# A change to a kernel

A Trainium2 kernel in raw Bass. Each change is traced through the code before it is run; then its result is given, and at the end why.

## The inputs

From the reference program:

~~~python
kernel_name = 'mk_gnn_resnorm_d4_gnn_r16_336a2b'
~~~

The reference program's inputs, by name, type and shape:

~~~text
x: float32 [6250, 64]
src: int32 [206250]
dst: int32 [206250]
edge_attr_64: float32 [206250, 64]
L0_gnn_W1: float32 [64, 64]
L0_gnn_b1: float32 [64]
L0_gnn_W2: float32 [64, 64]
L0_gnn_b2: float32 [64]
L1_gnn_We1: float32 [192, 128]
L1_gnn_be1: float32 [128]
L1_gnn_We2: float32 [128, 64]
L1_gnn_be2: float32 [64]
L1_gnn_Wn1: float32 [128, 128]
L1_gnn_bn1: float32 [128]
L1_gnn_Wn2: float32 [128, 64]
L1_gnn_bn2: float32 [64]
L2_gnn_W_key: float32 [64, 64]
L2_gnn_b_key: float32 [64]
L2_gnn_W_query: float32 [64, 64]
L2_gnn_b_query: float32 [64]
L2_gnn_W_value: float32 [64, 64]
L2_gnn_b_value: float32 [64]
L2_gnn_W_skip: float32 [64, 64]
L2_gnn_b_skip: float32 [64]
~~~

## The kernel

This version passes the check below. Parts that the changes do not touch are left out, as marked.

~~~python
import concourse.bass as bass
from concourse import mybir
from contextlib import ExitStack
N = 6250
E = 206250
D = 64
H = 128
P = 128
NB = -(-N // P)
NP = NB * P
FULL = N // NB
REST = N - FULL * NB
GROUP = 7
STEPS = NB // GROUP
EP = 125
# ... lines 16 to 20 left out
CH = 7
# ... lines 22 to 24 left out
def build(nc, x, src, dst, feat, W1, b1, W2, b2, We1, be1, We2, be2, Wn1, bn1, Wn2, bn2,
# ... lines 26 to 35 left out
    with ctx:
        def sb(name, shape, dt=f32):
            return ctx.enter_context(nc.sbuf_tensor(name, shape, dt))
        def sem(name):
            return ctx.enter_context(nc.semaphore(name))
# ... lines 41 to 49 left out
        slot_rows = nc.dram_tensor("slot_rows", (NB, 2 * NB, P), bf16, kind="Internal").ap()
        arena = sb("arena", [P, ARENA // 4])
        taken = {}
        def carve(kb, n, dt=f32, parts=P):
            a = int(kb * 256)
            size = {f32: 4, i32: 4, bf16: 2}[dt] * n
            b = a + -(-size // 4)
# ... lines 57 to 63 stand in the diff
        TB = carve(101, NB * (D + 1))
        SK = sb("SK", [P, NB, D])
        st = sb("st", [P, 8, NB])
        SUM, VAR, BDEG, DDEG, BINV, DINV, SCL, TMP = range(8)
# ... lines 68 to 88 stand in the diff
        scol = sb("scol", [EP, 1])
        slot = sb("slot", [EP, 1])
        sidx = sb("sidx", [EP, 1], i32)
        rowid = sb("rowid", [EP, 1])
        dup = sb("dup", [EP, 2])
# ... lines 94 to 116 left out
        vmark = sb("vmark", [1, 1])
# ... lines 118 to 167 left out
        half_of = [0, 1, 0, 1, 0, 1, 1]
        place_of = [4, 0, 5, 1, 6, 2, 3]
# ... lines 170 to 176 stand in the diff
        tab_ready = sem("tab_ready")
# ... lines 178 to 188 stand in the diff
        out_stored = sem("out_stored")
        const_ready = sem("const_ready")
# ... lines 191 to 254 left out
        eq_made = sem("eq_made")
        tot_made = sem("tot_made")
# ... lines 257 to 263 stand in the diff
        ftT_kept = sem("ftT_kept")
        fe_made = sem("fe_made")
# ... lines 266 to 294 stand in the diff
        GB = NB * NC
        GENERAL = [k for k in range(7) if k not in FAST] or list(range(7))
        OWN_STEPS = [4, 4, 4, 4, 7, 5, 4]
        TILES = {k: ET * sum(j < k for j in GENERAL) for k in range(7)}
        DONE = {k: sum(j < k for j in GENERAL) + 1 for k in range(7)}
# ... lines 300 to 304 left out
        def blocks(eng, body):
# ... lines 306 to 308 left out
            with eng.Fori(2, NB // 2 + 1) as i:
                body(i * 2 - 1, 1)
                body(i * 2, 0)
        @block.sync
# ... lines 313 to 339 stand in the diff
                first = sp.value_load(start_i[0:1, bass.ds(w, 1)], min_val=0, max_val=E - WE)
                sp.dma_start(srcw[:, bass.ds(w * WT, WT)], src[bass.ds(first, WE)].rearrange("(p t) -> p t", p=P))\
                    .then_inc(window_in, 16)
                sp.dma_start(dstw[:, bass.ds(w * WT, WT)], dst[bass.ds(first, WE)].rearrange("(p t) -> p t", p=P))\
# ... lines 344 to 348 left out
            sp.wait_ge(tab_ready, 1)
            sp.dma_start(nodes(tab[0]), TB).then_inc(tab_stored[0], 16)
# ... lines 351 to 353 left out
            def store_counts(w):
                for c in range(NC):
                    at = slice(c * CH * P, (c + 1) * CH * P)
                    sp.wait_ge(ct_kept, w * NC + (c + 1))
                    sp.dma_start(cnt_t[bass.ds(w, 1), :, at].rearrange("a p n -> p (a n)"), ct_c[c]).then_inc(cnt_stored[c], 16)
                    sp.wait_ge(cs_kept, w * NC + (c + 1))
                    sp.dma_start(cnt_s[bass.ds(w, 1), :, at].rearrange("a p n -> p (a n)"), cs_c[c]).then_inc(cnt_stored[c], 16)
# ... lines 361 to 389 left out
            def slots(k):
# ... lines 391 to 399 left out
                def load(w):
                    for c in range(NC):
                        if not isinstance(w, int):
                            sp.wait_ge(pre_made, w * NC + (m * GB + c + 1 - NC))
                        for kk, to in ((0, selS[c]), (1, selT[c])):
                            row = slot_rows[bass.ds(w, 1), kk * NB + c * CH:kk * NB + (c + 1) * CH, :]
                            sp.dma_start(to, row.rearrange("a k s -> a (k s)").to_broadcast((P, CH * P))).then_inc(slot_in[c], 16)
# ... lines 407 to 410 left out
                def store(w):
                    sp.wait_ge(zb_kept, w + (m * NB + 1))
                    sp.dma_start(acc[k][bass.ds(w * P, P), :], ystage[:, 0:w_]).then_inc(y_stored, 16)
# ... lines 414 to 419 left out
                sp.dma_start(AG[:, 0:NB * w_], nodes(acc[k][0:NP, :])).then_inc(agg_in[k], 16)
            def general(k):
                w = W_TAB[k]
# ... lines 423 to 431 stand in the diff
                        sp.wait_ge(tile_done, t + (TILES[4] + DONE[4]))
                        sp.dma_start(ft[:, :], ftv[:, bass.ts(t, 1), :].rearrange("p a f -> p (a f)")).then_inc(ft_in, 16)
                sp.wait_ge(added[k], 16 * ET)
                sp.dma_start(AG[:, 0:NB * w], nodes(acc[k][0:NP, :])).then_inc(agg_in[k], 16)
            for k in range(7):
                w = W_TAB[k]
                if k > 0:
                    sp.wait_ge(tab_ready, k + 1)
                if k == 0:
                    pass
                elif k < 2:
                    sp.dma_start(nodes(tab[k]), TB).then_inc(tab_stored[k], 16)
                elif k == 4:
                    sp.dma_start(nodes(tab[4]), NW[:, :, :].rearrange("p b f -> p (b f)")).then_inc(tab_stored[k], 16)
                    sp.dma_start(nodes(tab_src[4]), NV[:, :, :].rearrange("p b f -> p (b f)")).then_inc(tab_stored[k], 16)
                elif k == 5:
                    sp.dma_start(tab[5].rearrange("(p b) f -> p b f", p=P), NW[:, :, 0:D]).then_inc(tab_stored[k], 16)
                    sp.dma_start(nodes(tab_src[5]), NV[:, :, :].rearrange("p b f -> p (b f)")).then_inc(tab_stored[k], 16)
                else:
                    sp.dma_start(tab[k].rearrange("(p b) f -> p b f", p=P), NW[:, :, 0:D]).then_inc(tab_stored[k], 16)
# ... lines 452 to 454 left out
                    with sp.If(1 - fast):
                        general(k)
# ... lines 457 to 470 stand in the diff
            pool.memset(epsc[:, 0:1], EPS).then_inc(pool_const, 1)
            pool.memset(epsc[:, 1:2], DEG_EPS).then_inc(pool_const, 1)
            pool.wait_ge(pool_const, 4)
            pool.affine_select(out=ident[:, :], in_=ident[:, :], compare_op=ALU.not_equal, fill=1.0,
                               base=0, pattern=[[-1, P]], channel_multiplier=1).then_inc(pool_const, 1)
            pool.affine_select(out=lower[:, :], in_=lower[:, :], compare_op=ALU.is_ge, fill=1.0,
                               base=0, pattern=[[1, P]], channel_multiplier=-1).then_inc(pool_const, 1)
            pool.iota(rowid[:, :], pattern=[[0, 1]], base=NP, channel_multiplier=1,
                      allow_small_or_imprecise_dtypes=True).then_inc(pool_const, 1)
            def general(k):
# ... lines 481 to 487 stand in the diff
                    pool.nop(nofuse=True)
                    if k in (4, 5):
# ... lines 490 to 496 left out
                    pool.indirect_dma_start(acc[k], bass.IndirectOffsetOnAxis(ap=sidx[:, 0:1].bitcast(u32), axis=0),
                                            tot[:, 0:w], None, compute_op=ALU.add).then_inc(added[k], 16)
# ... lines 499 to 566 left out
        @block.tensor
        def _(pe):
# ... lines 569 to 603 stand in the diff
                    pe.wait_ge(cols, t + (TILES[k] + 1))
                    nc.tensor.matmul(PS[0:EP, 0:EP], scol[:, 0:1].to_broadcast((EP, EP)), ident[0:EP, 0:EP],
                                     start=True, stop=True).then_inc(sT_made, 1)
                    if k == 4:
# ... lines 608 to 611 left out
                        nc.tensor.matmul(PS[0:EP, 1536:1536 + H], ftT[:, :], we1[:, 0, :], start=True, stop=True)\
                            .then_inc(fe_made, 1)
                    pe.wait_ge(eq_made, t + (TILES[k] + 1))
                    nc.tensor.matmul(PS[0:EP, 512:512 + w], eq[:, :], msg[:, 0:w], start=True, stop=True)\
# ... lines 616 to 621 stand in the diff
                    pe.wait_ge(oh_made, w + 1)
                    for t in range(WT):
                        last = nc.tensor.matmul(PS[:, 512:512 + NB], upperb[:, :],
                                                ohx3[:, :, 1 + t:2 + t].rearrange("p b a -> p (b a)"),
                                                start=t == 0, stop=t == WT - 1)
                    last.then_inc(before_made, 1)
                    pe.wait_ge(ohr_made, w + 1)
                    for t in range(WT):
                        last = nc.tensor.matmul(PS[:, 1024:1024 + 2 * NB], ohr[:, t * P:(t + 1) * P],
                                                wpay[:, t * 2 * NB:(t + 1) * 2 * NB], start=t == 0, stop=t == WT - 1)
                    last.then_inc(slots_made, 1)
# ... lines 633 to 636 left out
            def make_counts():
                def body(w):
                    for c in range(NC):
# ... lines 640 to 647 left out
                        for j in range(CH):
# ... lines 649 to 651 left out
                            last = nc.tensor.matmul(PS[:, at + 1024 + j * P:at + 1024 + (j + 1) * P], ohs_c[c][:, cut],
# ... lines 653 to 657 left out
            def product(k):
# ... lines 659 to 662 left out
                def by_target(w):
                    m = sum(BY_DST[j] for j in PRODUCTS[:n])
                    for c in range(NC):
# ... lines 666 to 669 left out
                        for j in range(CH):
                            for s in range(3):
                                b = c * CH + j
                                last = nc.tensor.matmul(PS[:, half * 512:half * 512 + w_], cring[c][:, j * P:(j + 1) * P],
# ... lines 674 to 677 left out
                def by_source(w, first):
                    for c in range(NC):
                        pe.wait_ge(ring_in[c], 16 * w + 16 * (n * NB + 1))
                        for j in range(CH):
                            for s in range(3):
                                last = nc.tensor.matmul(PS[:, c * 512 + j * w_:c * 512 + (j + 1) * w_], cring[c][:, j * P:(j + 1) * P],
# ... lines 684 to 694 left out
            def slots(k):
# ... lines 696 to 698 left out
                def transpose_features(w, c, odd):
# ... lines 700 to 705 left out
                    for n, j in enumerate(PAIRS):
                        last = nc.tensor.transpose(PS[:, at + n * P:at + (n + 1) * P], fslot[c][:, j * D:(j + 2) * D], ident[:, :])
                    last.then_inc(fT_made, 1)
                def meet(w, c, odd):
# ... lines 710 to 716 left out
                    for j in range(CH):
                        cut = slice(j * P, (j + 1) * P)
                        b = c * CH + j
                        to = at + (place_of[j] if k == 4 else j) * P
                        for s in range(3):
                            last = nc.tensor.matmul(PS[:, to:to + P], selS[c][:, cut],
                                                    qsplit[:, (b * 3 + s) * H:(b * 3 + s + 1) * H],
                                                    start=s == 0 and (k != 4 or j < 2), stop=False, skip_group_check=True)
                        for s in range(3):
                            last = nc.tensor.matmul(PS[:, to:to + w_], selT[c][:, cut],
                                                    dsplit[:, bass.ds(w * (3 * w_) + s * w_, w_)],
                                                    start=False, stop=k != 4 and s == 2, skip_group_check=True)
                    if k == 4:
                        for j in range(CH):
                            to = at + place_of[j] * P
                            rows = slice(half_of[j] * D, (half_of[j] + 1) * D)
                            last = nc.tensor.matmul(PS[:, to:to + P], fT[i][rows, pair_of[j] * P:(pair_of[j] + 1) * P],
                                                    wtwo[rows, :], start=False, stop=True, skip_group_check=True)
                    last.then_inc(pre_made, 1)
                def add_up(w, c, odd):
# ... lines 737 to 740 left out
                    for j in range(CH):
                        for s in range(3):
                            last = nc.tensor.matmul(PS[:, 3072 + half * 512:3072 + half * 512 + w_], sumT[c][:, j * P:(j + 1) * P],
# ... lines 744 to 746 left out
                    last.then_inc(agg_made, 1)
# ... lines 748 to 761 left out
            def fast_or_general(k):
                with pe.If(fast):
# ... lines 764 to 804 stand in the diff
                    .then_inc(std_out, 1)
            def gates():
                with act.Fori(0, ET) as t:
# ... lines 808 to 926 left out
            linear("l0a")
            fast_or_general(2)
# ... lines 929 to 943 stand in the diff
            nc.scalar.activation(st[:, TMP, :], st[:, SUM, :], ACT.Sqrt, bias=epsc[:, 1:2]).then_inc(std_out, 1)
# ... lines 945 to 947 left out
        def _(dve):
            done = [0]
            def step(ins):
                done[0] += 1
                ins.then_inc(dve_step, 1)
# ... lines 953 to 987 stand in the diff
                step(V.tensor_tensor(NV[:, :, 0:D], XR[:, :, :], XR[:, :, :], ALU.mult))
# ... lines 989 to 995 stand in the diff
                step(V.tensor_scalar(st[:, to, :], st[:, of, :], 0.0, None, ALU.is_gt))
                step(V.tensor_tensor(st[:, to, :], st[:, to, :], st[:, TMP, :], ALU.mult))
            def edge_pass(k):
# ... lines 999 to 1005 stand in the diff
                        n[0] += 1
# ... lines 1007 to 1012 left out
                    V.tensor_scalar(slot[:, :], scol[:, :], -1.0, rowid[:, :], ALU.mult, ALU.add).then_inc(cols, 1)
# ... lines 1014 to 1017 left out
                    if k == 4:
                        dve.wait_ge(ftT_made, t + 1)
                        V.tensor_copy(ftT[:, :], PS[0:D, 1024:1024 + EP]).then_inc(ftT_kept, 1)
# ... lines 1021 to 1048 left out
            def place_edges():
                dve.wait_ge(const_ready, 13)
                dve.wait_ge(window_in, 32 * NB)
                TS, STT, TT = V.tensor_scalar, V.scalar_tensor_tensor, V.tensor_tensor
# ... lines 1053 to 1078 left out
                def body(w):
# ... lines 1080 to 1098 left out
                    for t in range(WT):
                        last = TS(ohr[:, t * P:(t + 1) * P], iota1[:, :], rank[:, t:t + 1], None, ALU.is_equal)
# ... lines 1101 to 1114 left out
            def make_counts():
                def body(w):
                    for c in range(NC):
                        if not isinstance(w, int):
                            dve.wait_ge(cnt_made, w * NC + (c + 1 - NC))
                        for k, to in ((0, ohs_c[c]), (1, oht_c[c])):
                            last = V.tensor_tensor(
# ... lines 1122 to 1131 left out
            def product(k):
# ... lines 1133 to 1155 left out
                else:
                    dve.wait_ge(ring_used, (n + 1) * NB * NC)
                    for c in range(NC):
                        last = V.tensor_copy(AG[:, c * CH * w_:(c + 1) * CH * w_], PS[:, c * 512:c * 512 + CH * w_])
# ... lines 1160 to 1240 left out
            TB3 = TB.rearrange("p (b f) -> p b f", b=NB)
            def sums(w):
                return AG[:, 0:NB * w].rearrange("p (b f) -> p b f", b=NB)
# ... lines 1244 to 1251 stand in the diff
            fast = dve.value_load(flag_i[0:1, 0:1], min_val=0, max_val=1)
            fast_or_general(0)
            step(V.tensor_copy(st[:, BDEG, :], sums(D + 1)[:, :, D:D + 1].rearrange("p b a -> p (b a)")))
            inverse(BINV, BDEG)
            dve.wait_ge(tab_stored[0], 16)
            step(V.memset(TB3[:, :, D:D + 1], 1.0))
            V.tensor_tensor(TB3[:, :, 0:D], sums(D + 1)[:, :, 0:D], per_node(BINV, D), ALU.mult).then_inc(tab_ready, 1)
# ... lines 1259 to 1297 stand in the diff
            step(V.reciprocal(st[:, DINV, :], st[:, DINV, :]))
            V.tensor_tensor(st[:, SUM, :], st[:, DDEG, :], st[:, DINV, :], ALU.mult).then_inc(std_in, 1)
            root()
            step(V.reciprocal(st[:, SCL, :], st[:, TMP, :]))
            step(V.tensor_tensor(SK[:, :, :], XR[:, :, :], per_node(SCL, D), ALU.mult))
            V.tensor_copy(NW[:, :, 0:D], SK[:, :, :]).then_inc(tab_ready, 1)
            step(V.tensor_tensor(st[:, SCL, :], st[:, SCL, :], st[:, DINV, :], ALU.mult))
            fast_or_general(6)
# ... lines 1306 to 1312 stand in the diff
        'L2_gnn_W_key', 'L2_gnn_b_key', 'L2_gnn_W_query', 'L2_gnn_b_query', 'L2_gnn_W_value', 'L2_gnn_b_value',
        'L2_gnn_W_skip', 'L2_gnn_b_skip']
_OUTS = [((N, D), 'float32')]
def kernel(**inputs):
# ... lines 1317 to 1321 left out
    arrays, args = {}, []
    for name in _INS:
        a = _np.ascontiguousarray(inputs[name])
        arrays[f"in_{name}_dram"] = a
        args.append(nc.dram_tensor(f"in_{name}_dram", a.shape, _mybir.dt.from_np(a.dtype), kind="ExternalInput").ap())
    for i, (shape, dtype) in enumerate(_OUTS):
        dt = _mybir.dt.from_np(_np.dtype(dtype))
        args.append(nc.dram_tensor(f"out_{i}_dram", shape, dt, kind="ExternalOutput").ap())
# ... lines 1330 to 1332 left out
~~~

## The check

Each version is built for the chip and then run in the instruction-level simulator with its race detector on. The run must end, and the outputs must be finite and agree with the reference within bounds. A version can fail by a data race, a semaphore race, a deadlock, NaN or inf, wrong values, a read of memory that it has not written, or a refusal by the build. The simulator fills memory that was never written with NaN and refuses most reads of bytes that still belong to an earlier tile.

## Change 1, to the kernel above

~~~diff
--- before.py
+++ after.py
@@ -57,7 +57,8 @@
             assert b * 4 <= ARENA, (kb, n)
             v = arena[0:parts, a:b]
             return v if dt is f32 else v.bitcast(dt)[:, 0:n]
-        XR = sb("XR", [P, NB, D])
+        XA = sb("XA", [P, NB, D + 2])
+        XR = XA[:, :, 0:D]
         AG = carve(26, NB * H)
         NW = carve(51, NB * H).rearrange("p (b f) -> p b f", b=NB)
         NV = carve(76, NB * H).rearrange("p (b f) -> p b f", b=NB)
@@ -68,21 +69,24 @@
         ident = sb("ident", [P, P])
         lower = sb("lower", [P, P])
         ones_row = sb("ones_row", [1, P])
-        w1 = sb("w1", [D, D])
-        w2 = sb("w2", [D, D])
+        w1x = sb("w1x", [D + 1, D])
+        w2x = sb("w2x", [D + 1, D])
+        wpq = sb("wpq", [D + 1, 2 * H])
+        wkq = sb("wkq", [D + 1, 2 * H])
+        wn1a = sb("wn1a", [D, H])
+        wn1x = sb("wn1x", [D + 2, H])
+        be2c = sb("be2c", [D, D + 2])
+        we2T = sb("we2T", [D, H])
+        wfold = sb("wfold", [H, H])
+        bn2b = sb("bn2b", [P, D])
         we1 = sb("we1", [D, 3, H])
         we2 = sb("we2", [H, D])
         wtwo = sb("wtwo", [P, H])
-        wn1 = sb("wn1", [D, 2, H])
         wn2 = sb("wn2", [H, D])
-        wks = sb("wks", [D, H])
-        wqv = sb("wqv", [D, H])
-        brow = sb("brow", [1, 8, H])
-        B1, B2, BE1, BN1, BN2, BKS, BQV = range(7)
-        be2b = sb("be2b", [P, D])
         epsc = sb("epsc", [P, 2])
-        xG = carve(114, 2 * GROUP * H).rearrange("p (a n) -> p a n", a=2)
-        xT = [carve(121 + 7 * i, 2 * GROUP * P).rearrange("p (a n) -> p a n", a=2) for i in range(2)]
+        XT = carve(114, NB * P)
+        AT = carve(76, NB * P)
+        h2T = carve(51, NB * P)
         isrc = carve(26, ET, i32, EP)
         idst = carve(33, ET, i32, EP)
         gcol = sb("gcol", [EP, 2], i32)
@@ -170,7 +174,7 @@
         PS = ctx.enter_context(nc.psum_tensor("PS", [P, 8 * 512], f32))
         weights_in = sem("weights_in")
         edges_in = sem("edges_in")
-        edges2_in = [sem(f"edges2_in{k}") for k in range(7)]
+        edges2_in = sem("edges2_in")
         x_in = sem("x_in")
         pool_const = sem("pool_const")
         dve_step = sem("dve_step")
@@ -178,11 +182,19 @@
         tab_stored = [sem(f"tab_stored{k}") for k in range(7)]
         agg_in = [sem(f"agg_in{k}") for k in range(7)]
         lin_in = sem("lin_in")
-        xG_in = sem("xG_in")
+        weights_clear = sem("weights_clear")
+        fold_made = sem("fold_made")
+        fold_kept = sem("fold_kept")
+        tb_ones = sem("tb_ones")
         xT_made = sem("xT_made")
         xT_copied = sem("xT_copied")
+        aT_made = sem("aT_made")
+        aT_copied = sem("aT_copied")
+        hid_made = sem("hid_made")
+        hid_kept = sem("hid_kept")
         lin_made = sem("lin_made")
         lin_kept = sem("lin_kept")
+        lin_kept_q = sem("lin_kept_q")
         std_in = sem("std_in")
         std_out = sem("std_out")
         out_ready = sem("out_ready")
@@ -257,7 +269,7 @@
         tot_ready = sem("tot_ready")
         added = [sem(f"added{k}") for k in range(7)]
         tile_done = sem("tile_done")
-        zeroed = [sem(f"zeroed{k}") for k in range(7)]
+        zeroed = sem("zeroed")
         vec = sem("vec")
         ft_in = sem("ft_in")
         ftT_made = sem("ftT_made")
@@ -266,29 +278,19 @@
         gate_in = sem("gate_in")
         gate_out = sem("gate_out")
         block = ctx.enter_context(nc.Block())
-        WEIGHTS = 16 * 22
-        LIN = {
-            "l0a": ([("NW", w1, D)], B1, D),
-            "l0b": ([("NW", w2, D)], B2, D),
-            "l1p": ([("XR", we1[:, 1, :], D)], BE1, H),
-            "l1q": ([("XR", we1[:, 2, :], D)], None, H),
-            "l1s": ([("AG", we2, H)], None, D),
-            "l1h": ([("NW", wn1[:, 0, :], D), ("XR", wn1[:, 1, :], D)], BN1, H),
-            "l1o": ([("NV", wn2, H)], BN2, D),
-            "l2k": ([("XR", wks, D)], BKS, H),
-            "l2q": ([("XR", wqv, D)], BQV, H),
-        }
-        ORDER = list(LIN)
-        arrays = {"NW": NW, "XR": XR, "NV": NV}
-        made = {}
-        count = 0
-        for name in ORDER:
-            made[name] = count
-            count += STEPS * len(LIN[name][0])
-        def columns(which, i, w):
-            if which == "AG":
-                return AG[:, bass.ds(i * (GROUP * H), GROUP * H)].rearrange("p (b f) -> p b f", b=GROUP)
-            return arrays[which][:, bass.ds(i * GROUP, GROUP), 0:w]
+        WEIGHTS = 16 * 25
+        LIN = ["l0a", "l0b", "l1pq", "l1h", "l2"]
+        UNITS = {"l0a": 7, "l0b": 7, "l1pq": 25, "l1h": 7, "l2": 25}
+        units_before = {name: sum(UNITS[j] for j in LIN[:n]) for n, name in enumerate(LIN)}
+        turns_before = {name: STEPS * n for n, name in enumerate(LIN)}
+        def unit_blocks(name, u):
+            n = -(-NB // UNITS[name])
+            return range(u * n, min(NB, u * n + n))
+        def units_of_step(name, i):
+            return [u for u in range(UNITS[name]) if unit_blocks(name, u)[-1] // GROUP == i]
+        CHUNKS = -(-NB // 4)
+        def chunk_nodes(c):
+            return slice(c * 4 * P, min(NB, c * 4 + 4) * P)
         PRODUCTS = [0, 1, 2, 3, 6]
         SLOT_PASSES = [4, 5]
         FAST = list(range(7))
@@ -313,27 +315,33 @@
         def _(sp):
             n = 0
             with nc.allow_non_contiguous_dma(reason="small weights"):
-                for to, of in ((w1[:, :], W1), (w2[:, :], W2), (we1[:, :, :], We1.rearrange("(c d) h -> d c h", c=3)),
-                               (we2[:, :], We2), (wn1[:, :, :], Wn1.rearrange("(c d) h -> d c h", c=2)),
-                               (wn2[:, :], Wn2), (wks[:, 0:D], Wk), (wks[:, D:H], Ws),
-                               (wqv[:, 0:D], Wq), (wqv[:, D:H], Wv)):
+                for to, of in ((w1x[0:D, :], W1), (w2x[0:D, :], W2), (we1[:, :, :], We1.rearrange("(c d) h -> d c h", c=3)),
+                               (wpq[0:D, 0:H], We1[D:2 * D, :]), (wpq[0:D, H:2 * H], We1[2 * D:3 * D, :]),
+                               (we2[:, :], We2), (wn1a[:, :], Wn1[0:D, :]), (wn2[:, :], Wn2),
+                               (wkq[0:D, 0:D], Wk), (wkq[0:D, D:2 * D], Ws),
+                               (wkq[0:D, 2 * D:3 * D], Wq), (wkq[0:D, 3 * D:4 * D], Wv)):
                     sp.dma_start(to, of).then_inc(weights_in, 16)
                     n += 16
-                for row, c0, of in ((B1, 0, b1), (B2, 0, b2), (BE1, 0, be1), (BN1, 0, bn1), (BN2, 0, bn2),
-                                    (BKS, 0, bk), (BKS, D, bs), (BQV, 0, bq), (BQV, D, bv)):
-                    w = of.shape[0]
-                    sp.dma_start(brow[0:1, row, c0:c0 + w], of.rearrange("(a n) -> a n", a=1)).then_inc(weights_in, 16)
+                for to, of in ((w1x[D:D + 1, :], b1), (w2x[D:D + 1, :], b2), (wpq[D:D + 1, 0:H], be1),
+                               (wkq[D:D + 1, 0:D], bk), (wkq[D:D + 1, D:2 * D], bs),
+                               (wkq[D:D + 1, 2 * D:3 * D], bq), (wkq[D:D + 1, 3 * D:4 * D], bv)):
+                    sp.dma_start(to, of.rearrange("(a n) -> a n", a=1)).then_inc(weights_in, 16)
                     n += 16
-                sp.dma_start(be2b[:, :], be2.rearrange("(a n) -> a n", a=1).to_broadcast((P, D))).then_inc(weights_in, 16)
-                n += 16
+                sp.wait_ge(weights_clear, 3)
+                sp.dma_start(wn1x[0:D, :], Wn1[D:2 * D, :]).then_inc(weights_in, 16)
+                sp.dma_start(wn1x[D:D + 1, :], bn1.rearrange("(a n) -> a n", a=1)).then_inc(weights_in, 16)
+                sp.dma_start(be2c[:, D + 1:D + 2], be2.rearrange("(n a) -> n a", a=1)).then_inc(weights_in, 16)
+                n += 48
                 for h in range(2):
                     sp.dma_start(wtwo[h * D:(h + 1) * D, :], We1[0:D, :]).then_inc(weights_in, 16)
                     n += 16
-            assert n == WEIGHTS
+                sp.dma_start(bn2b[:, :], bn2.rearrange("(a n) -> a n", a=1).to_broadcast((P, D))).then_inc(weights_in, 16)
+                n += 16
+            assert n == WEIGHTS, n
             sp.dma_start(idst[:, :], dst.rearrange("(p t) -> p t", p=EP)).then_inc(edges_in, 16)
             sp.wait_ge(pool_const, 2)
-            sp.dma_start(XR[0:FULL, :, :], x[0:FULL * NB, :].rearrange("(p b) f -> p b f", p=FULL)).then_inc(x_in, 16)
-            sp.dma_start(XR[FULL:FULL + 1, 0:REST, :],
+            sp.dma_start(SK[0:FULL, :, :], x[0:FULL * NB, :].rearrange("(p b) f -> p b f", p=FULL)).then_inc(x_in, 16)
+            sp.dma_start(SK[FULL:FULL + 1, 0:REST, :],
                          x[FULL * NB:N, :].rearrange("(p b) f -> p b f", p=1)).then_inc(x_in, 16)
             sp.wait_ge(start_ready, 1)
             with sp.Fori(0, NB) as w:
@@ -423,9 +431,9 @@
                 sp.wait_ge(tab_stored[k], 32 if k in (4, 5) else 16)
                 z = acc[k].rearrange("(r p) f -> p r f", p=P)
                 sp.dma_start(z, zero[:, 0:w].rearrange("p (a w) -> p a w", a=1).to_broadcast((P, NB + 1, w)))\
-                    .then_inc(zeroed[k], 16)
-                sp.dma_start(isrc, src.rearrange("(p t) -> p t", p=EP)).then_inc(edges2_in[k], 16)
-                sp.dma_start(idst, dst.rearrange("(p t) -> p t", p=EP)).then_inc(edges2_in[k], 16)
+                    .then_inc(zeroed, 16)
+                sp.dma_start(isrc, src.rearrange("(p t) -> p t", p=EP)).then_inc(edges2_in, 16)
+                sp.dma_start(idst, dst.rearrange("(p t) -> p t", p=EP)).then_inc(edges2_in, 16)
                 if k == 4:
                     ftv = feat.rearrange("(p t) f -> p t f", p=EP)
                     with sp.Fori(0, ET) as t:
@@ -457,14 +465,19 @@
                 else:
                     general(k)
             sp.wait_ge(out_ready, 1)
-            sp.dma_start(out[0:FULL * NB, :].rearrange("(p b) f -> p b f", p=FULL), XR[0:FULL, :, :]).then_inc(out_stored, 16)
+            sp.dma_start(out[0:FULL * NB, :].rearrange("(p b) f -> p b f", p=FULL), SK[0:FULL, :, :]).then_inc(out_stored, 16)
             sp.dma_start(out[FULL * NB:N, :].rearrange("(p b) f -> p b f", p=1),
-                         XR[FULL:FULL + 1, 0:REST, :]).then_inc(out_stored, 16)
+                         SK[FULL:FULL + 1, 0:REST, :]).then_inc(out_stored, 16)
             sp.wait_ge(out_stored, 32)
         @block.gpsimd
         def _(pool):
+            pool.memset(wn1x[:, :], 0.0).then_inc(weights_clear, 1)
+            pool.wait_ge(weights_clear, 1)
+            pool.memset(wpq[D:D + 1, H:2 * H], 0.0).then_inc(weights_clear, 1)
+            pool.wait_ge(weights_clear, 2)
+            pool.memset(be2c[:, :], 0.0).then_inc(weights_clear, 1)
             pool.memset(zero[:, :], 0.0).then_inc(pool_const, 1)
-            pool.memset(XR[:, :, :], 0.0).then_inc(pool_const, 1)
+            pool.memset(SK[:, :, :], 0.0).then_inc(pool_const, 1)
             pool.memset(ident[:, :], 0.0).then_inc(pool_const, 1)
             pool.memset(lower[:, :], 0.0).then_inc(pool_const, 1)
             pool.memset(ones_row[:, :], 1.0).then_inc(pool_const, 1)
@@ -481,7 +494,7 @@
                 w = W_TAB[k]
                 pool.wait_ge(tab_stored[k], 32 if k in (4, 5) else 16)
                 idx = lambda c: bass.IndirectOffsetOnAxis(ap=gcol[:, c:c + 1].bitcast(u32), axis=0)
-                pool.wait_ge(zeroed[k], 16)
+                pool.wait_ge(zeroed, 16 * k + 16)
                 pool.memset(mark[:, k:k + 1], 0.0).then_inc(tile_done, 1)
                 with pool.Fori(0, ET) as t:
                     pool.wait_ge(cols, t + (TILES[k] + 1))
@@ -569,35 +582,81 @@
             pe.wait_ge(pool_const, 10)
             pe.wait_ge(const_ready, 12)
             pe.wait_ge(weights_in, WEIGHTS)
-            def linear(name):
-                terms, bias, wo = LIN[name]
-                at = ORDER.index(name)
-                def transposes(i):
-                    for a, (which, wt, wi) in enumerate(terms):
-                        pe.wait_ge(xT_copied, i * len(terms) + made[name] + a + 1)
-                        pe.wait_ge(xG_in, i * len(terms) + made[name] + a + 1)
-                        for j in range(GROUP):
-                            last = nc.tensor.matmul(PS[0:wi, a * 1024 + j * P:a * 1024 + (j + 1) * P],
-                                                    xG[:, a, j * wi:(j + 1) * wi], ident[:, :], start=True, stop=True)
-                        last.then_inc(xT_made, 1)
-                def products(i, odd):
-                    pe.wait_ge(xT_copied, i * len(terms) + (made[name] + len(terms) + 1))
-                    pe.wait_ge(lin_kept, i + (at * STEPS + 1))
+            def fold_weights():
+                nc.tensor.transpose(PS[0:D, 0:H], we2[:, :], ident[:, :]).then_inc(fold_made, 1)
+                pe.wait_ge(fold_kept, 1)
+                nc.tensor.matmul(PS[:, 512:512 + H], we2T[:, :], wn1a[:, :], start=True, stop=True)
+                nc.tensor.matmul(PS[0:D + 2, 1024:1024 + H], be2c[:, :], wn1a[:, :], start=True, stop=True).then_inc(fold_made, 1)
+            def turn(name, i, src, wi):
+                if i >= 2:
+                    pe.wait_ge(xT_copied, turns_before[name] + i - 1)
+                for j in range(GROUP):
+                    at = i % 2 * 1024 + j * P
+                    last = nc.tensor.transpose(PS[0:wi, at:at + P], src[:, i * GROUP + j, 0:wi], ident[:, :])
+                last.then_inc(xT_made, 1)
+            def linear(name, src, weight, wo):
+                pe.wait_ge(lin_in, LIN.index(name) + 1)
+                turn(name, 0, src, D + 1)
+                for i in range(STEPS):
+                    if i + 1 < STEPS:
+                        turn(name, i + 1, src, D + 1)
+                    pe.wait_ge(xT_copied, turns_before[name] + i + 1)
+                    for u in units_of_step(name, i):
+                        if u >= 4:
+                            pe.wait_ge(lin_kept, units_before[name] + u - 3)
+                            if wo == 2 * H:
+                                pe.wait_ge(lin_kept_q, (UNITS["l1pq"] if name == "l2" else 0) + u - 3)
+                        for j, b in enumerate(unit_blocks(name, u)):
+                            at = 2048 + u % 4 * 512 + j * wo
+                            last = nc.tensor.matmul(PS[:, at:at + wo], XT[0:D + 1, b * P:(b + 1) * P], weight[:, :],
+                                                    start=True, stop=True)
+                        last.then_inc(lin_made, 1)
+            def node_mlp():
+                name = "l1h"
+                AG3 = AG.rearrange("p (b f) -> p b f", b=NB)
+                pe.wait_ge(lin_in, LIN.index(name) + 1)
+                for i in range(STEPS):
+                    turn(name, i, XA, D + 2)
+                def turn_sums(i):
+                    if i < 2:
+                        pe.wait_ge(xT_copied, turns_before[name] + STEPS - 1 + i)
+                    else:
+                        pe.wait_ge(aT_copied, i - 1)
                     for j in range(GROUP):
-                        o = PS[:, 2048 + j * wo:2048 + (j + 1) * wo]
-                        for a, (which, wt, wi) in enumerate(terms):
-                            last = nc.tensor.matmul(o, xT[odd][0:wi, a, j * P:(j + 1) * P], wt[:, :],
-                                                    start=a == 0, stop=bias is None and a == len(terms) - 1)
-                        if bias is not None:
-                            last = nc.tensor.matmul(o, ones_row[0:1, :], brow[0:1, bias, 0:wo], start=False, stop=True)
+                        at = (i + 1) % 2 * 1024 + j * P
+                        last = nc.tensor.transpose(PS[:, at:at + P], AG3[:, i * GROUP + j, :], ident[:, :])
+                    last.then_inc(aT_made, 1)
+                def hidden(c):
+                    at = 2048 + c % 2 * 512
+                    cols_ = chunk_nodes(c)
+                    n = cols_.stop - cols_.start
+                    if c >= 2:
+                        pe.wait_ge(hid_kept, c - 1)
+                    nc.tensor.matmul(PS[:, at:at + n], wn1x[:, :], XT[0:D + 2, cols_], start=True, stop=False)
+                    pe.wait_ge(aT_copied, (cols_.stop // P - 1) // GROUP + 1)
+                    nc.tensor.matmul(PS[:, at:at + n], wfold[:, :], AT[:, cols_], start=False, stop=True).then_inc(hid_made, 1)
+                def outputs(u):
+                    blocks_ = unit_blocks(name, u)
+                    pe.wait_ge(hid_kept, blocks_[-1] // 4 + 1)
+                    if u >= 2:
+                        pe.wait_ge(lin_kept, units_before[name] + u - 1)
+                    for j, b in enumerate(blocks_):
+                        at = 3072 + u % 2 * 512 + j * D
+                        last = nc.tensor.matmul(PS[:, at:at + D], h2T[:, b * P:(b + 1) * P], wn2[:, :], start=True, stop=True)
                     last.then_inc(lin_made, 1)
-                transposes(0)
-                with pe.Fori(0, STEPS // 2) as i:
-                    transposes(i * 2 + 1)
-                    products(i * 2, 0)
-                    transposes(i * 2 + 2)
-                    products(i * 2 + 1, 1)
-                products(STEPS - 1, 0)
+                turn_sums(0)
+                sums_turned, put = 1, 0
+                for c in range(CHUNKS):
+                    while sums_turned < min(STEPS, (4 * c + 7) // GROUP + 1):
+                        turn_sums(sums_turned)
+                        sums_turned += 1
+                    hidden(c)
+                    while put < STEPS and unit_blocks(name, put)[-1] // 4 < c:
+                        outputs(put)
+                        put += 1
+                while put < STEPS:
+                    outputs(put)
+                    put += 1
             def edge_pass(k):
                 w = W_TAB[k]
                 with pe.Fori(0, ET) as t:
@@ -616,6 +675,7 @@
                         .then_inc(tot_made, 1)
             def place_edges():
                 pe.wait_ge(counted, 1)
+                pe.wait_ge(fold_kept, 3)
                 nc.tensor.matmul(PS[0:1, 0:NB], ones_col[0:EP, :], cnt[0:EP, :], start=True, stop=True).then_inc(start_made, 1)
                 ohx3 = ohx.rearrange("p (b t) -> p b t", b=NB)
                 with pe.Fori(0, NB) as w:
@@ -764,41 +824,51 @@
                     (slots if k in SLOT_PASSES else product)(k)
                 with pe.If(1 - fast):
                     edge_pass(k)
+            fold_weights()
             place_edges()
             make_counts()
             pe.wait_ge(flag_ready, 1)
             fast = pe.value_load(flag_i[0:1, 0:1], min_val=0, max_val=1)
             fast_or_general(0)
             fast_or_general(1)
-            linear("l0a")
+            linear("l0a", NW, w1x, D)
             fast_or_general(2)
             fast_or_general(3)
-            linear("l0b")
-            linear("l1p")
-            linear("l1q")
+            linear("l0b", NW, w2x, D)
+            linear("l1pq", XA, wpq, 2 * H)
             fast_or_general(4)
-            linear("l1s")
-            linear("l1h")
-            linear("l1o")
-            linear("l2k")
-            linear("l2q")
+            node_mlp()
+            linear("l2", XA, wkq, 2 * H)
             fast_or_general(5)
             fast_or_general(6)
         @block.scalar
         def _(act):
             act.wait_ge(pool_const, 7)
-            nc.scalar.activation(epsc[0:1, 0:1], epsc[0:1, 0:1], ACT.Copy).then_inc(xT_copied, 1)
-            def linear(name):
-                terms, bias, wo = LIN[name]
-                def copies(i, odd):
-                    for a, (which, wt, wi) in enumerate(terms):
-                        act.wait_ge(xT_made, i * len(terms) + (made[name] + a + 2))
-                        nc.scalar.activation(xT[odd][0:wi, a, :], PS[0:wi, a * 1024:a * 1024 + GROUP * P], ACT.Copy)\
-                            .then_inc(xT_copied, 1)
-                with act.Fori(0, STEPS // 2) as i:
-                    copies(i * 2, 0)
-                    copies(i * 2 + 1, 1)
-                copies(STEPS - 1, 0)
+            def copy_turned(name, i, wi):
+                act.wait_ge(xT_made, turns_before[name] + i + 1)
+                at = i % 2 * 1024
+                nc.scalar.activation(XT[0:wi, i * GROUP * P:(i + 1) * GROUP * P], PS[0:wi, at:at + GROUP * P], ACT.Copy)\
+                    .then_inc(xT_copied, 1)
+            def linear(name, to=None):
+                copy_turned(name, 0, D + 1)
+                for i in range(STEPS):
+                    if i + 1 < STEPS:
+                        copy_turned(name, i + 1, D + 1)
+                    if to is None:
+                        continue
+                    for u in units_of_step(name, i):
+                        bs_ = unit_blocks(name, u)
+                        act.wait_ge(lin_made, units_before[name] + u + 1)
+                        o = PS[:, 2048 + u % 4 * 512:2048 + u % 4 * 512 + len(bs_) * 2 * H].rearrange("p (b f) -> p b f", f=2 * H)
+                        nc.scalar.activation(to[:, bs_[0]:bs_[-1] + 1, :], o[:, :, H:2 * H], ACT.Copy).then_inc(lin_kept_q, 1)
+            def node_mlp():
+                for i in range(STEPS):
+                    copy_turned("l1h", i, D + 2)
+                for c in range(CHUNKS):
+                    cols_ = chunk_nodes(c)
+                    at = 2048 + c % 2 * 512
+                    act.wait_ge(hid_made, c + 1)
+                    nc.scalar.activation(h2T[:, cols_], PS[:, at:at + cols_.stop - cols_.start], ACT.Relu).then_inc(hid_kept, 1)
             def norm(n):
                 act.wait_ge(std_in, n + 1)
                 nc.scalar.activation(st[:, TMP, :], st[:, VAR, :], ACT.Sqrt, bias=epsc[:, 0:1], scale=1.0 / D)\
@@ -929,15 +999,11 @@
             fast_or_general(3)
             linear("l0b")
             norm(0)
-            linear("l1p")
-            linear("l1q")
+            linear("l1pq", NV)
             fast_or_general(4)
-            linear("l1s")
-            linear("l1h")
-            linear("l1o")
+            node_mlp()
             norm(1)
-            linear("l2k")
-            linear("l2q")
+            linear("l2", NV)
             fast_or_general(5)
             norm(2)
             act.wait_ge(std_in, 4)
@@ -953,35 +1019,36 @@
                 dve.wait_ge(dve_step, done[0])
             V = nc.vector
             step(V.memset(st[:, :, :], 0.0))
-            V.memset(gcol[:, :], 0).then_inc(xT_made, 1)
-            V.memset(TB, 1.0).then_inc(lin_kept, 1)
+            step(V.memset(gcol[:, :], 0))
+            step(V.memset(XA[:, :, D:D + 1], 1.0))
+            V.memset(TB, 1.0).then_inc(tb_ones, 1)
             def per_node(row, w):
                 return st[:, row, :].rearrange("p (b a) -> p b a", a=1).to_broadcast((P, NB, w))
-            def keep(name, to, relu=False):
-                terms, bias, wo = LIN[name]
-                at = ORDER.index(name)
-                def bring(i):
-                    for a, (which, wt, wi) in enumerate(terms):
-                        dve.wait_ge(xT_made, i * len(terms) + (made[name] + 1))
-                        V.tensor_copy(xG[:, a, 0:GROUP * wi].rearrange("p (b f) -> p b f", b=GROUP),
-                                      columns(which, i, wi)).then_inc(xG_in, 1)
-                def take(i):
-                    dve.wait_ge(lin_made, i + (at * STEPS + 1))
-                    o = PS[:, 2048:2048 + GROUP * wo].rearrange("p (b f) -> p b f", b=GROUP)
-                    t = to[:, bass.ds(i * GROUP, GROUP), 0:wo]
-                    V.tensor_scalar(t, o, 0.0 if relu else 1.0, None, ALU.max if relu else ALU.mult).then_inc(lin_kept, 1)
-                dve.wait_ge(lin_in, at + 1)
-                bring(0)
-                with dve.Fori(0, STEPS - 1) as i:
-                    bring(i + 1)
-                    take(i)
-                take(STEPS - 1)
-                dve.wait_ge(lin_kept, (at + 1) * STEPS + 1)
+            def units(name, f):
+                wo = 2 * H if UNITS[name] == 25 else D
+                for u in range(UNITS[name]):
+                    bs_ = unit_blocks(name, u)
+                    dve.wait_ge(lin_made, units_before[name] + u + 1)
+                    at = (3072 + u % 2 * 512) if name == "l1h" else (2048 + u % 4 * 512)
+                    o = PS[:, at:at + len(bs_) * wo].rearrange("p (b f) -> p b f", f=wo)
+                    f(slice(bs_[0], bs_[-1] + 1), o).then_inc(lin_kept, 1)
+                dve.wait_ge(lin_kept, units_before[name] + UNITS[name])
+            def copy_turned_sums():
+                for i in range(STEPS):
+                    dve.wait_ge(aT_made, i + 1)
+                    at = (i + 1) % 2 * 1024
+                    V.tensor_copy(AT[:, i * GROUP * P:(i + 1) * GROUP * P], PS[:, at:at + GROUP * P]).then_inc(aT_copied, 1)
+            def fold_weights():
+                dve.wait_ge(fold_made, 1)
+                V.tensor_copy(we2T[:, :], PS[0:D, 0:H]).then_inc(fold_kept, 1)
+                dve.wait_ge(fold_made, 2)
+                V.tensor_copy(wfold[:, :], PS[:, 512:512 + H]).then_inc(fold_kept, 1)
+                V.tensor_tensor(wn1x[:, :], wn1x[:, :], PS[0:D + 2, 1024:1024 + H], ALU.add).then_inc(fold_kept, 1)
             norms = [0]
             def root():
                 norms[0] += 1
                 dve.wait_ge(std_out, norms[0])
-            def layer_norm():
+            def layer_norm(to=None):
                 step(V.tensor_reduce(st[:, SUM, :], XR[:, :, :], AX.X, ALU.add))
                 step(V.tensor_scalar(st[:, SUM, :], st[:, SUM, :], 1.0 / D, None, ALU.mult))
                 step(V.tensor_tensor(XR[:, :, :], XR[:, :, :], per_node(SUM, D), ALU.subtract))
@@ -989,7 +1056,7 @@
                 V.tensor_reduce(st[:, VAR, :], NV[:, :, 0:D], AX.X, ALU.add).then_inc(std_in, 1)
                 root()
                 step(V.reciprocal(st[:, TMP, :], st[:, TMP, :]))
-                step(V.tensor_tensor(XR[:, :, :], XR[:, :, :], per_node(TMP, D), ALU.mult))
+                step(V.tensor_tensor(XR if to is None else to, XR[:, :, :], per_node(TMP, D), ALU.mult))
             def inverse(to, of):
                 step(V.tensor_scalar(st[:, TMP, :], st[:, of, :], 1.0, None, ALU.max))
                 step(V.reciprocal(st[:, TMP, :], st[:, TMP, :]))
@@ -999,7 +1066,7 @@
                 w = W_TAB[k]
                 steps = OWN_STEPS[k]
                 by = idst if BY_DST[k] else isrc
-                dve.wait_ge(edges2_in[k], 32)
+                dve.wait_ge(edges2_in, 32 * k + 32)
                 with dve.Fori(0, ET) as t:
                     n = [0]
                     def own(ins):
@@ -1244,8 +1311,10 @@
             dve.wait_ge(pool_const, 10)
             dve.wait_ge(x_in, 32)
             dve.wait_ge(weights_in, WEIGHTS)
-            dve.wait_ge(lin_kept, 1)
-            V.tensor_copy(TB3[:, :, 0:D], XR[:, :, :]).then_inc(tab_ready, 1)
+            dve.wait_ge(tb_ones, 1)
+            V.tensor_copy(TB3[:, :, 0:D], SK[:, :, :]).then_inc(tab_ready, 1)
+            step(V.tensor_copy(XR[:, :, :], SK[:, :, :]))
+            fold_weights()
             count_blocks()
             place_edges()
             make_counts()
@@ -1259,39 +1328,40 @@
             fast_or_general(1)
             step(V.tensor_copy(st[:, DDEG, :], sums(D + 1)[:, :, D:D + 1].rearrange("p b a -> p (b a)")))
             inverse(DINV, DDEG)
+            step(V.tensor_copy(XA[:, :, D + 1], st[:, BDEG, :]))
+            step(V.memset(NW[:, :, D:D + 1], 1.0))
             V.tensor_tensor(NW[:, :, 0:D], sums(D + 1)[:, :, 0:D], per_node(DINV, D), ALU.mult).then_inc(lin_in, 1)
-            keep("l0a", NW, relu=True)
-            V.tensor_scalar(NW[:, :, 0:D], NW[:, :, 0:D], 1.0, None, ALU.mult).then_inc(tab_ready, 1)
+            units("l0a", lambda at, o: V.tensor_scalar(NW[:, at, 0:D], o, 0.0, None, ALU.max))
+            V.memset(vmark[:, :], 0.0).then_inc(tab_ready, 1)
             fast_or_general(2)
             V.tensor_tensor(NW[:, :, 0:D], sums(D), per_node(BINV, D), ALU.mult).then_inc(tab_ready, 1)
             fast_or_general(3)
+            step(V.memset(NW[:, :, D:D + 1], 1.0))
             V.tensor_tensor(NW[:, :, 0:D], sums(D), per_node(DINV, D), ALU.mult).then_inc(lin_in, 1)
-            keep("l0b", NW)
-            step(V.tensor_tensor(XR[:, :, :], XR[:, :, :], NW[:, :, 0:D], ALU.add))
+            units("l0b", lambda at, o: V.tensor_tensor(XR[:, at, :], XR[:, at, :], o, ALU.add))
             layer_norm()
-            V.memset(st[:, SUM, :], 0.0).then_inc(lin_in, 2)
-            keep("l1p", NW)
-            keep("l1q", NV)
+            V.memset(st[:, SUM, :], 0.0).then_inc(lin_in, 1)
+            units("l1pq", lambda at, o: V.tensor_copy(NW[:, at, :], o[:, :, 0:H]))
+            dve.wait_ge(lin_kept_q, UNITS["l1pq"])
             V.memset(st[:, SUM, :], 0.0).then_inc(tab_ready, 1)
             fast_or_general(4)
             V.memset(st[:, VAR, :], 0.0).then_inc(lin_in, 1)
-            keep("l1s", NW)
-            step(V.tensor_tensor(NV[:, :, 0:D], per_node(BDEG, D),
-                                 be2b[:, :].rearrange("p (a f) -> p a f", a=1).to_broadcast((P, NB, D)), ALU.mult))
-            V.tensor_tensor(NW[:, :, 0:D], NW[:, :, 0:D], NV[:, :, 0:D], ALU.add).then_inc(lin_in, 1)
-            keep("l1h", NV, relu=True)
-            V.memset(st[:, VAR, :], 0.0).then_inc(lin_in, 1)
-            keep("l1o", NW)
-            step(V.tensor_tensor(XR[:, :, :], XR[:, :, :], NW[:, :, 0:D], ALU.add))
+            copy_turned_sums()
+            dve.wait_ge(xT_copied, turns_before["l2"])
+            step(V.tensor_tensor(XR[:, :, :], XR[:, :, :], bn2b[:, :].rearrange("p (a f) -> p a f", a=1).to_broadcast((P, NB, D)),
+                                 ALU.add))
+            units("l1h", lambda at, o: V.tensor_tensor(XR[:, at, :], XR[:, at, :], o, ALU.add))
             layer_norm()
-            V.memset(st[:, SUM, :], 0.0).then_inc(lin_in, 2)
-            keep("l2k", NW)
-            keep("l2q", NV)
-            step(V.tensor_copy(SK[:, :, :], NW[:, :, D:H]))
+            V.memset(st[:, SUM, :], 0.0).then_inc(lin_in, 1)
+            def keys_and_skips(at, o):
+                V.tensor_copy(NW[:, at, 0:D], o[:, :, 0:D])
+                return V.tensor_tensor(XR[:, at, :], XR[:, at, :], o[:, :, D:H], ALU.add)
+            dve.wait_ge(xT_copied, turns_before["l2"] + STEPS)
+            units("l2", keys_and_skips)
+            dve.wait_ge(lin_kept_q, 2 * UNITS["l1pq"])
             V.memset(st[:, SUM, :], 0.0).then_inc(tab_ready, 1)
             fast_or_general(5)
             step(V.tensor_tensor(XR[:, :, :], XR[:, :, :], sums(D), ALU.add))
-            step(V.tensor_tensor(XR[:, :, :], XR[:, :, :], SK[:, :, :], ALU.add))
             layer_norm()
             step(V.tensor_scalar(st[:, DDEG, :], st[:, DDEG, :], 1.0, None, ALU.add))
             step(V.tensor_scalar(st[:, DINV, :], st[:, DDEG, :], DEG_EPS, None, ALU.add))
@@ -1306,7 +1376,7 @@
             step(V.tensor_tensor(SK[:, :, :], SK[:, :, :], sums(D), ALU.add))
             step(V.tensor_tensor(SK[:, :, :], SK[:, :, :], per_node(SCL, D), ALU.mult))
             step(V.tensor_tensor(XR[:, :, :], XR[:, :, :], SK[:, :, :], ALU.add))
-            layer_norm()
+            layer_norm(SK[:, :, :])
             V.memset(st[:, SUM, :], 0.0).then_inc(out_ready, 1)
 _INS = ['x', 'src', 'dst', 'edge_attr_64', 'L0_gnn_W1', 'L0_gnn_b1', 'L0_gnn_W2', 'L0_gnn_b2',
         'L1_gnn_We1', 'L1_gnn_be1', 'L1_gnn_We2', 'L1_gnn_be2', 'L1_gnn_Wn1', 'L1_gnn_bn1', 'L1_gnn_Wn2', 'L1_gnn_bn2',
~~~

### Trace

1. Inventory, in diff order.
- XR becomes a view of XA [P, 49, 66].
- New weights w1x, w2x, wpq, wkq, wn1a, wn1x, be2c, we2T, wfold, bn2b. XT sits at 114 KB, AT at 76 (NV's bytes), h2T at 51 (NW's bytes).
- edges2_in and zeroed become single semaphores. New: weights_clear, fold_*, tb_ones, aT_*, hid_*, lin_kept_q. xG_in goes.
- LIN, UNITS and the chunk tables are new, with WEIGHTS = 16*25.
- SP: weight loads; x is loaded to SK and out is stored from SK.
- Pool: three memsets, and SK is cleared.
- PE: fold_weights, turn, linear, node_mlp.
- ACT: copy_turned, linear, node_mlp.
- DVE: units, copy_turned_sums, fold_weights, and a new main sequence.

2. Constants: NB = 49, GROUP = 7, STEPS = 7, CHUNKS = 13. XT takes 49*128*4 = 25088 bytes, so 114 to 138.5 KB. The old xT ended at 142 KB by size (128 + 2*7*128*4 bytes = 7 KB gives 135), so the new end is 3.5 KB higher. ARENA is on an omitted line, so the assert cannot be evaluated. The separate tensors shrink: about 5.1 KB of new weights against 6.9 KB removed, plus 392 bytes for XA.

3. Do the weight DMAs reach WEIGHTS? The first list has 12, the second 7, then 3, 2 and 1: 25 in all, and the assert holds. wn1x and be2c are cleared before `sp.wait_ge(weights_clear, 3)`. wpq[D, H:2H] is cleared by Pool, and the be1 load touches other columns. Every byte of wkq's row D is loaded.

4. Fold. we2 [128,64] is transposed into PS[0:64, 0:128]. `matmul(we2T, wn1a)` gives We2 @ Wn1a. be2c has be2 in column 65, so output row 65 is be2 @ Wn1a and the other rows are 0. DVE adds this to wn1x with one PSUM input. Row 64 is bn1 and pairs with XA column D = 1; row 65 pairs with XA column D+1 = BDEG. PE waits `fold_kept, 3` before bank 0 is written again, so the algebra and the order both hold.

5. New columns. XA[:, :, D] is set once to 1.0, XA[:, :, D+1] is copied from BDEG before l0a, and NW[:, :, D] is set before l0a and again before l0b. XR is filled from SK. No unwritten column enters a turn.

6. lin_in: PE waits for 1, 2, 3, 4, 5, and DVE increments once before each of l0a, l0b, l1pq, l1h, l2. The counts agree.

7. linear, l0a. turn(0) uses banks 0-1 and turn(1) banks 2-3; turn(2) waits xT_copied >= 1, turn(6) >= 5. Unit u is blocks 7u..7u+6, written to bank 4 + u%4; u = 4 waits lin_kept >= 1. DVE's write of NW blocks 0..6 follows lin_made 1, after the turn that read them. ACT copies run ahead without waiting for DVE. No cycle appears.

8. l1pq. There are 25 units of two blocks, the last being block 48. Each unit fills one bank with 512 columns. DVE reads `o[:, :, 0:H]` and ACT reads `o[:, :, H:2*H]` after the same lin_made. Can both be in one bank at once? Yes: nothing orders them. The Trainium skill's PSUM page says that reads by ScalarE and VectorE in one bank and quadrant collide even at disjoint columns. They are read-only accesses to disjoint bytes, though, so an overlap test on addresses would not see a conflict. This hazard depends on timing and stays open.

9. General passes. zeroed reaches 16k+16 and edges2_in 32k+32, since GENERAL is all seven passes. SP waits `added[k]` before pass k+1's increments, so the shared semaphores are separated.

10. node_mlp on PE: turns 0..6 of XA. turn_sums(0) waits xT_copied at turns_before+6, uses 1024 and so follows the copy of turn 5. turn_sums(1) waits turns_before+7 and uses 0. That also covers all of XT before hidden(0).

11. PE's chunk loop turns sums while `sums_turned < min(STEPS, (4 * c + 7) // GROUP + 1)`:
- c = 0: 2; c = 1: 2; c = 2: 3; c = 3: 3; c = 4: 4; c = 5: 4; c = 6: 31//7+1 = 5; c = 7: 35//7+1 = 6.
hidden(6) covers blocks 24..27 and waits aT_copied >= 27//7+1 = 4, which DVE can supply.

12. outputs(put) runs when `unit_blocks(name, put)[-1] // 4 < c`. Unit 0 ends at block 6 (6//4 = 1), so it runs at c = 2. Unit 1 ends at 13 (3), at c = 4. Unit 2 ends at 20 (5), at c = 6.

13. At c = 6, outputs(2) has u >= 2 and executes `pe.wait_ge(lin_kept, units_before[name] + u - 1)`. units_before["l1h"] = 7 + 7 + 25 = 39, so the wait is for 40. After l1pq lin_kept is exactly 39, as the old initial increment moved to tb_ones. The 40th comes from unit 0 of DVE's `units("l1h", ...)`.

14. Does DVE get there? Its order is `copy_turned_sums()`, a wait on xT_copied, the bn2b add, then units("l1h"). copy_turned_sums runs i = 0..6, each with `dve.wait_ge(aT_made, i + 1)`. At i = 5 it needs aT_made >= 6.

15. aT_made when PE stands at outputs(2): turn_sums(0..4) have been issued, so the value is 5. turn_sums(5) is issued only at c = 7, behind the blocked wait. PE waits for lin_kept 40 from DVE, and DVE waits for aT_made 6 from PE.

16. Could another engine break the cycle? ACT's node_mlp increments only xT_copied and hid_kept. aT_made is incremented only in turn_sums. The cycle uses no data-dependent value and is outside the fast and general branches.

17. Remaining code, briefly: l2 adds into XR only after `xT_copied, turns_before["l2"] + STEPS`, so all transposes of XA have been read first. The final layer_norm writes SK, which SP stores after out_ready.

18. Weighing. The PE/DVE cycle in l1h is met on every schedule. The shared bank reads of l1pq come earlier, but they touch disjoint bytes and conflict only by timing. The ARENA assert cannot be judged. The forecast is that the run stops in node_mlp, with PE at lin_kept >= 40 and DVE at aT_made >= 6.

Verdict before the run: it deadlocks (chance of passing: 3 in 100).

### Result

The version failed with a data race.

~~~text
PsumBankConflict: PSUM bank conflict (core 0): Activation READ(PS) and the earlier DVE READ(PS) both use PSUM bank 4, partitions 0-31, and nothing orders them: the earlier instruction is DVE instruction #3384 and engine Activation is only synchronized with DVE instructions through #3383.
Prior Instruction I-13522 : DVE TensorCopy wait:S[lin_made]>=15 out=[dt.float32@arena_set+13056:[[37632, 128], [1, 256]]] in=[dt.float32@PS_set+2048:[[4096, 128], [256, 2], [1, 128]]]  update:S[lin_kept]++1
Current Instruction I-11216 : ACT Activation wait:S[lin_made]>=15 out=[dt.float32@arena_set+19456:[[37632, 128], [1, 256]]] in=[dt.float32@PS_set+2176:[[4096, 128], [256, 2], [1, 128]], 0, 1, 0] func=ActivationFunctionType.Copy  update:S[lin_kept_q]++1
~~~

## Trying a fix

Step 8: ACT I-11216 and DVE I-13522 both wait only lin_made >= 15, then read bank 4. ACT must also wait for the unit's lin_kept, in l1pq and l2. Steps 13-15 remain: outputs(2) must follow turn_sums(6). DVE's all-turns wait before l2 would similarly block PE's unit 4.

~~~diff
--- before.py
+++ after.py
@@ -652,5 +652,5 @@
                         sums_turned += 1
                     hidden(c)
-                    while put < STEPS and unit_blocks(name, put)[-1] // 4 < c:
+                    while put < STEPS and (put < 2 or sums_turned == STEPS) and unit_blocks(name, put)[-1] // 4 < c:
                         outputs(put)
                         put += 1
@@ -860,4 +860,5 @@
                         bs_ = unit_blocks(name, u)
                         act.wait_ge(lin_made, units_before[name] + u + 1)
+                        act.wait_ge(lin_kept, units_before[name] + u + 1)
                         o = PS[:, 2048 + u % 4 * 512:2048 + u % 4 * 512 + len(bs_) * 2 * H].rearrange("p (b f) -> p b f", f=2 * H)
                         nc.scalar.activation(to[:, bs_[0]:bs_[-1] + 1, :], o[:, :, H:2 * H], ACT.Copy).then_inc(lin_kept_q, 1)
@@ -1357,5 +1358,4 @@
                 V.tensor_copy(NW[:, at, 0:D], o[:, :, 0:D])
                 return V.tensor_tensor(XR[:, at, :], XR[:, at, :], o[:, :, D:H], ALU.add)
-            dve.wait_ge(xT_copied, turns_before["l2"] + STEPS)
             units("l2", keys_and_skips)
             dve.wait_ge(lin_kept_q, 2 * UNITS["l1pq"])
~~~

ACT reads a unit only after DVE's last read of it; DVE needs no ACT read within the loop, so no cycle forms. In l1h all seven sums are turned by c = 9, before outputs(2). In l2 each lin_made follows the transposes of its blocks, so the XR writes stay ordered without the removed wait. The risk is a hidden fault in pass 4 or later, where left-out lines share arena bytes. Passing is likelier than not. Chance of passing: 77 in 100.

The patched version passed the check.

The run confirms the three hunks together; none was run alone, and the patched version was not run on a chip. The patch cures the shared-bank fault, since ACT's read of a unit is now ordered behind both of DVE's reads in `l2` and its one in `l1pq`. The try's words that DVE needs no ACT read within the loop hold only for direct waits: PE writes unit `u` only after `lin_kept_q` counts ACT's read of unit `u - 4`, and DVE waits for that unit's `lin_made`. That read is of an earlier unit, so still no cycle forms. The patch gives up their overlap within a unit, and `outputs(2)` now starts only after `hidden(9)`. Interleaving DVE's sum copies with its output units is another place to mend the `l1h` cycle.

## Why change 1 failed

The rule comes from the Trainium skill's PSUM page and the message alike: two engines may not use one bank and quadrant at once, even when both only read and their columns are disjoint.

Before the change, in the linear layers, DVE alone read the product banks from column 2048, in `take`, and ACT's copies read only the transposes below it.

A chip would be harmed if the reads overlap. The same page reports `PSUM_COLLISION` and mostly wrong data.

The trace in hindsight. Step 8 found the exact pair and the right rule, then set it aside: "an overlap test on addresses would not see a conflict". That assumed a byte-range checker, but the simulator's detector also tests PSUM by bank and partitions, as the message shows. It tests for missing order, so this fault is certain on every schedule, and `l1pq` precedes `l1h`. Step 18 therefore ranked wrongly.

The cycle of steps 13 to 16 recounts correctly, but no run reached it. The patched version removes it with `(put < 2 or sums_turned == STEPS)`.

Step 17 is right about the order that the wait gives, but misses that the wait cannot be met. In `l2`, DVE's `dve.wait_ge(xT_copied, turns_before["l2"] + STEPS)` needs 35 before any unit is taken. PE at i = 1, u = 4 waits for `lin_kept` 46 + 1 = 47, with only three of the seven `l2` turns issued, so `xT_copied` stops at 31. That is a second deadlock, which no run reached either, and the patched version drops the wait. Each unit overwrites only blocks already turned and multiplied.

Step 2 says that the old `xT` ended at 142 KB. Its own sum gives 135 KB, and the 3.5 KB rests on that figure. Step 8 gives every unit 512 columns, but the last one is block 48 alone, with 256; the conflict does not turn on that.

To carry over. When one bank and quadrant of PSUM is handed to two reading engines by a single semaphore, treat it as a conflict whatever the columns, unless a wait orders the two reads. When a consumer gains a wait on the whole of a loop, check that the producer, before it finishes that loop, needs none of the increments that the consumer makes after the wait.
